# A change to a kernel

A Trainium2 kernel in raw Bass. Each change is traced through the code before it is run; then its result is given, and at the end why.

## The inputs

The reference program's inputs, by name, type and shape:

~~~text
x: float32 [32, 56, 256]
ctx_2048: float32 [32, 1500, 256]
mask_BxS2_ik0: int32 [32, 1500]
g_xattn: float32 [1]
g_ffn: float32 [1]
L0_xattn_Wq: float32 [256, 256]
L0_xattn_bq: float32 [256]
L0_xattn_Wk: float32 [256, 256]
L0_xattn_bk: float32 [256]
L0_xattn_Wv: float32 [256, 256]
L0_xattn_bv: float32 [256]
L0_xattn_Wo: float32 [256, 256]
L0_xattn_bo: float32 [256]
L0_xattn_ln_gamma: float32 [256]
L0_xattn_ln_beta: float32 [256]
L0_xattn_residual_scale: float32 []
L0_ffn_w_router: float32 [256, 8]
L0_ffn_w_fc: float32 [8, 256, 256]
L0_ffn_w_proj: float32 [8, 256, 256]
~~~

## The kernel

This version passes the check below. Parts that the changes do not touch are left out, as marked.

~~~python
import concourse.bass as bass
from concourse import mybir
from contextlib import ExitStack
B, S, D, T = 32, 56, 256, 1500
NH, HD = 16, 16
P = 128
KD = D // P
TC = 125
GC = 4
TG = TC * GC
NG = T // TG
NC = NG * GC
TOK = B * S
NT = TOK // P
NP = B // 2
PW = 2 * S
PG = 2 * NG
PC = 2 * NC
RT = 12
ST = 4
HS = NH // ST
HW = HS * HD
NE = 8
FT = 256
NF = TOK // FT
VW = HD + 1
PB = 4
UN = PC // 2
NW = 2 * NE
NB = 4
CST = (P, P, NE, HS, KD, KD)
EPS = 1e-5
EXP_HI = 5.184705528587072e21
EXP_LO = 1.9287498479639178e-22
BIG = 3.0e38
FAR = 1.0e30
SCALE = HD ** -0.5
RES_SCALE_MAX = 0.3
def gated_cross_attention_moe(nc, a, x1_dram, out):
    fp32, fp32r, i32 = mybir.dt.float32, mybir.dt.float32r, mybir.dt.int32
    ALU = mybir.AluOpType
    ACT = mybir.ActivationFunctionType
    AX = mybir.AxisListType
    with ExitStack() as ctx:
        def sem(name):
            return ctx.enter_context(nc.semaphore(name))
        def sb(name, shape, dt=fp32, scope=ctx):
            return scope.enter_context(nc.sbuf_tensor(name, shape, dt))
        def plain(ap):
            return ap.bitcast(fp32)
        def wait(eng, s, value):
            if not isinstance(value, int) or value > 0:
                eng.wait_ge(s, value)
        def step(f, e):
            return f * NE + e if isinstance(f, int) else None
        yT_hi = sb("yT_hi", [P, KD, TOK], fp32r)
        yT_lo = sb("yT_lo", [P, KD, TOK], fp32r)
# ... lines 58 to 86 left out
        att = ExitStack()
        wk_hi = sb("wk_hi", [P, KD, D], fp32r, scope=att)
        wk_lo = sb("wk_lo", [P, KD, D], fp32r, scope=att)
        wv_hi = sb("wv_hi", [P, KD, D], fp32r, scope=att)
        wv_lo = sb("wv_lo", [P, KD, D], fp32r, scope=att)
        wq = sb("wq", [P, KD, D], scope=att)
        m_bias = sb("m_bias", [P, B * NC], scope=att)
        xnT = sb("xnT", [P, KD, PW], scope=att)
        qT = sb("qT", [P, KD, PW], scope=att)
        raw = sb("raw", [P, 2, KD, TG], scope=att)
        c_hi = sb("c_hi", [P, 2, KD, TG], fp32r, scope=att)
        c_lo = sb("c_lo", [P, 2, KD, TG], fp32r, scope=att)
        kh = sb("kh", [P, 2, KD, TG], fp32r, scope=att)
        kl = sb("kl", [P, 2, KD, TG], fp32r, scope=att)
        vst = sb("vst", [P, 2, GC, NH, VW], scope=att)
        q_rnd = sb("q_rnd", [P, KD, S], fp32r, scope=att)
# ... lines 103 to 130 left out
        sc_ps = ctx.enter_context(nc.psum_tensor("sc_ps", [P, 4, 512], fp32))
        k_ps = ctx.enter_context(nc.psum_tensor("k_ps", [P, KD, 512], fp32))
        v_ps = ctx.enter_context(nc.psum_tensor("v_ps", [P, 512], fp32))
        o_ps = ctx.enter_context(nc.psum_tensor("o_ps", [P, 512], fp32))
        side_ps = k_ps[:, 0, :]
        logit_ps = [k_ps[:, 1, :], o_ps[:, :]]
        first_side = sc_ps[:, 0, :]
        first_v = [v_ps[:, :], sc_ps[:, 3, :]]
        cst_in = sem("cst_in")
        row_in = sem("row_in")
        mask_in = sem("mask_in")
        wk_in = sem("wk_in")
        wq_in = sem("wq_in")
        wv_in = sem("wv_in")
        wo_in = sem("wo_in")
        ones_done = sem("ones_done")
        o_clear = sem("o_clear")
        whi_done = sem("whi_done")
        wlo_done = sem("wlo_done")
        m_ready = sem("m_ready")
        tanh_done = sem("tanh_done")
        scale_done = sem("scale_done")
        wr_split = sem("wr_split")
        raw_in = [sem(f"raw_in{i}") for i in range(2)]
        ctx_hi = sem("ctx_hi")
        ctx_split = sem("ctx_split")
        kproj_done = sem("kproj_done")
        vproj_done = sem("vproj_done")
        k_hi = sem("k_hi")
        k_lo = sem("k_lo")
        v_evac = sem("v_evac")
        q_step = sem("q_step")
        q_ready = sem("q_ready")
        scores_done = sem("scores_done")
        exp_done = sem("exp_done")
        clip_done = sem("clip_done")
        pv_done = sem("pv_done")
        o_evac = sem("o_evac")
        sum_split = sem("sum_split")
        sel_done = sem("sel_done")
        xq_in = sem("xq_in")
        xn_done = sem("xn_done")
        xt_done = sem("xt_done")
        xT_done = sem("xT_done")
        qp_done = sem("qp_done")
        qT_done = sem("qT_done")
        xr_in = sem("xr_in")
        xb_done = sem("xb_done")
        sum_done = sem("sum_done")
        sum_evac = sem("sum_evac")
# ... lines 181 to 212 left out
        def bcast(ap, n):
            return ap.partition_broadcast(n)
        @block.sync
        def _(sp):
            sp.dma_start(raw[:, 0, :, :], a["ctxT"][0]).then_inc(raw_in[0], 16)
            sp.dma_start(cst[:, :], a["cst"]).then_inc(cst_in, 16)
            sp.dma_start(wv[:, :, :], a["wv"]).then_inc(wv_in, 16)
            sp.dma_start(mask_i[0:TC, :], a["mask"]).then_inc(mask_in, 16)
            sp.dma_start(raw[:, 1, :, :], a["ctxT"][1]).then_inc(raw_in[1], 16)
            sp.dma_start(wr[:, :, :], a["wr"]).then_inc(wr_split, 16)
            sp.dma_start(wo[:, :, :], a["wo"]).then_inc(wo_in, 16)
            def load_group(n, s):
                wait(sp, ctx_split, KD * (n - 1))
                sp.dma_start(raw[:, s, :, :], a["ctxT"][bass.ds(n, 1)].squeeze(0)).then_inc(raw_in[s], 16)
            def pack(i):
                sp.wait_ge(norm_done, i + 1)
                for q in range(ST):
                    sp.dma_start(rec[q * 32 + HD:q * 32 + 2 * HD, 0:ST:2, :],
                                 rec[q * 32:q * 32 + HD, 1:ST:2, :]).then_inc(packed, 16)
            for n in range(2, PG):
                load_group(n, n % 2)
            for q in range(PG):
                load_group(PG + q, q % 2)
            with sp.Fori(2, NP) as i:
                for q in range(PG):
                    load_group(i * PG + q, q % 2)
                    if q == 0:
                        pack(i - 2)
            pack(NP - 2)
            sp.wait_ge(pv_done, B * NC)
            for part, (t0, t1, pairs) in enumerate(((0, 2, NP - 1), (2, RT, NP - 1), (RT, NT, NP))):
                sp.wait_ge(x1_out, 16 * pairs)
                sp.dma_start(acc[:, t0:t1, :], x1_dram[t0 * P:t1 * P, :].rearrange("(t p) d -> p t d", p=P))\
                    .then_inc(acc_in[part], 16)
                if part == 0:
                    pack(NP - 1)
            for f in range(NF):
# ... lines 250 to 253 left out
        def _(pool):
# ... lines 255 to 257 left out
            def inv_std(ln, i):
                pool.wait_ge(var_done[ln], i + 1)
                pool.tensor_tensor(rstd[ln][0:PW, :], var_e[ln][0:PW, :], mhalf[0:PW, :], ALU.pow)\
                    .then_inc(rstd_done[ln], 1)
            def x_plus_beta(i):
                pool.wait_ge(xr_in, 16 * i + 16)
                pool.tensor_tensor(xr[0:PW, :], xr[0:PW, :], bet[0:PW, :], ALU.add).then_inc(xb_done, 1)
            def expert_lo(i):
                pool.wait_ge(wehi_done, i + 1)
                pool.tensor_tensor(we_lo[:, bass.ds(i, 1), :, :].squeeze(1), w_raw[:, :, :],
                                   plain(we_hi[:, bass.ds(i, 1), :, :].squeeze(1)), ALU.subtract).then_inc(welo_done, 1)
            def pair(i, first=False, final=False):
                expert_lo(i)
                if not final:
                    inv_std(0, i + 1)
                if not first:
                    x_plus_beta(i - 1)
                    inv_std(1, i - 1)
                    inv_std(2, i - 1)
            inv_std(0, 0)
            pool.wait_ge(scale_done, 4)
            pair(0, first=True)
            with pool.Fori(1, NP - 1) as i:
                pair(i)
            pair(NP - 1, final=True)
            def h_low(f):
                for e in range(NE):
                    u = f * NE + e
                    at = step(f, e)
                    pool.wait_ge(hhi_done, u + 1)
                    pool.tensor_tensor(h_lo[:, e % NB, :, :], h_sq[:, e % 2, :, :], plain(h_hi[:, e % NB, :, :]),
                                       ALU.subtract).then_inc(hlo_done, 1)
                    if at == 5:
                        x_plus_beta(NP - 1)
                        inv_std(1, NP - 1)
                    if at == 6:
                        inv_std(2, NP - 1)
# ... lines 295 to 298 left out
        def _(pe):
            def mm3(ps, w_h, w_l, m_h, m_l, first, last):
                pe.matmul(ps, w_h, m_h, start=first, stop=False)
                pe.matmul(ps, w_h, m_l, start=False, stop=False)
                return pe.matmul(ps, w_l, m_h, start=False, stop=last)
            def k_proj(n, m, s, side=None):
                if m == 0:
                    pe.wait_ge(ctx_split, KD * (n + 1))
                if side:
                    wait(pe, *side)
                wait(pe, k_lo, KD * (n - 1) + m + 1)
                ws = slice(m * P, (m + 1) * P)
                for k in range(KD):
                    last = mm3(k_ps[:, m, 0:TG], wk_hi[:, k, ws], wk_lo[:, k, ws], c_hi[:, s, k, :], c_lo[:, s, k, :],
                               k == 0, k == KD - 1)
                last.then_inc(kproj_done, 1)
            def v_proj(n, half, s):
                v_bank = first_v[half] if isinstance(n, int) and n == 0 else v_ps
                if v_bank is v_ps:
                    wait(pe, v_evac, 2 * n + half)
                for j in range(2):
                    cs = slice((2 * half + j) * TC, (2 * half + j + 1) * TC)
                    for k in range(KD):
                        last = mm3(v_bank[0:TC, j * D:(j + 1) * D], c_hi[:, s, k, cs], c_lo[:, s, k, cs],
                                   wv_hi[:, k, :], wv_lo[:, k, :], k == 0, k == KD - 1)
                last.then_inc(vproj_done, 1)
            def scores(i, c):
                n = i * PC + c
                b, g = c // NC, c // GC
                if c % NC == 0:
                    pe.wait_ge(q_ready, 4 * i + 2 * b + 2)
                if c % GC == 0:
                    pe.wait_ge(k_lo, KD * (i * PG + g + 1))
                wait(pe, exp_done, n - 1)
                cs = slice(c % GC * TC, (c % GC + 1) * TC)
                for m in range(KD):
                    for term, (k, q) in enumerate(((kh, q_hi), (kh, q_lo), (kl, q_hi))):
                        for r in range(2):
                            rows = slice(r * HW, (r + 1) * HW)
                            last = pe.matmul(sc_ps[0:TC, 2 * (c % 2) + r, m * HS * S:(m + 1) * HS * S],
                                             k[rows, g % 2, m, cs], q[rows, b, m, :, :], start=term == 0, stop=term == 2)
                last.then_inc(scores_done, 1)
            def pv(i, c):
                n = i * PC + c
                if c % NC == 0:
                    wait(pe, o_evac, 2 * i + c // NC)
                if c % 2 == 0:
                    pe.wait_ge(v_evac, i * UN + c // 2 + 1)
                    pe.wait_ge(clip_done, n + 2)
                for h in range(NH):
                    col, q = divmod(h, ST)
                    at = (h // HS % 2 * KD + h // (2 * HS)) * HS + h % HS
                    last = pe.matmul(o_ps[q * 32:q * 32 + VW, col * S:(col + 1) * S], vst[0:TC, c // GC % 2, c % GC, h, :],
                                     prob[0:TC, c % PB, at * S:(at + 1) * S], start=(c % NC == 0 and col == 0),
                                     stop=(c % NC == NC - 1), skip_group_check=True)
                last.then_inc(pv_done, 1)
            def x_transpose(i, bank=side_ps):
                pe.wait_ge(xn_done, i + 1)
                for k in range(KD):
                    last = pe.transpose(bank[:, k * PW:(k + 1) * PW], xn[0:PW, k * P:(k + 1) * P], ident[0:PW, 0:PW])
                last.then_inc(xt_done, 1)
            def q_proj(i, bank=side_ps):
                pe.wait_ge(xT_done, i + 1)
                for m in range(KD):
                    for k in range(KD):
                        last = pe.matmul(bank[:, m * PW:(m + 1) * PW], wq[:, k, m * P:(m + 1) * P], xnT[:, k, :],
                                         start=(k == 0), stop=(k == KD - 1))
                last.then_inc(qp_done, 1)
            def spread_sums(i):
                pe.wait_ge(sum_split, 4 * i + 4)
                pe.matmul(side_ps[:, 0:ST * PW], sumsel_r[:, :], sum_hi[:, :, :], start=True, stop=False)
                pe.matmul(side_ps[:, 0:ST * PW], sumsel_r[:, :], sum_lo[:, :, :], start=False, stop=True).then_inc(sum_done, 1)
            def out_proj(i):
                pe.wait_ge(packed, 16 * ST * (i + 1))
                for k in range(KD):
                    last = pe.matmul(side_ps[0:PW, 0:D], rec[:, 2 * k, :], wo[:, k, :], start=(k == 0), stop=(k == KD - 1))
                last.then_inc(op_done, 1)
            def y_transpose(i):
                pe.wait_ge(y_done, i + 1)
                for k in range(KD):
                    last = pe.transpose(side_ps[:, k * PW:(k + 1) * PW], dlt[0:PW, k * P:(k + 1) * P], ident[0:PW, 0:PW])
                last.then_inc(yt_done, 1)
            def router(part, t):
                ts = slice(t * P, (t + 1) * P)
                both = logit_ps[part][:, t * 2 * NE:(t + 1) * 2 * NE]
                pe.matmul(both, yT_hi[:, 0, ts], wr_2[:, 0, :, :], start=True, stop=False, skip_group_check=True)
                for k in range(KD):
                    pe.matmul(both[:, 0:NE], yT_lo[:, k, ts], wr_2[:, k, 0, :], start=False, stop=False, skip_group_check=True)
                pe.matmul(both, yT_hi[:, 1, ts], wr_2[:, 1, :, :], start=False, stop=True, skip_group_check=True)\
                    .then_inc(lg_done, 1)
            def pair(i, first=False, final=False):
                freed = {}
                if not first:
                    freed.update({0: (ylo_done, i), 2: (sum_evac, i), 8: (dlt_evac, i)})
                if not final:
                    freed.update({4: (xT_done, i + 2), 6: (qT_done, i + 2)})
                for u in range(UN):
                    q, half = divmod(u, 2)
                    n = i * PG + q + 1
                    more = not (final and q == PG - 1)
                    scores(i, 2 * u)
                    if first and u == 0:
                        pe.wait_ge(v_evac, 2)
                    scores(i, 2 * u + 1)
                    if more:
                        k_proj(n, half, (q + 1) % 2, freed.get(u))
                        v_proj(n, half, (q + 1) % 2)
                        if half == 1:
                            pe.wait_ge(k_lo, KD * n + 1)
                    if u == 1 and not first:
                        spread_sums(i - 1)
                    if u == 3 and not final:
                        x_transpose(i + 1)
                    if u == 5 and not final:
                        q_proj(i + 1)
                    if u == 7 and not first:
                        out_proj(i - 1)
                    if u == 10 and final:
                        pe.wait_ge(ylo_done, NP - 1)
                        pe.wait_ge(wr_split, 18)
                        pe.wait_ge(k_lo, KD * B * NG)
                        for t in range(RT):
                            router(0, t)
                    if u == 11 and not first:
                        y_transpose(i - 1)
                    if first and u == 1:
                        pe.wait_ge(o_clear, 1)
                    if not (first and u == 0):
                        for d in (2, 1):
                            pv(*((i, 2 * u - d) if u > 0 else (i - 1, PC - d)))
            pe.wait_ge(cst_in, 16)
            x_transpose(0, first_side)
            pe.wait_ge(wq_in, 16)
            q_proj(0, first_side)
            pe.wait_ge(wlo_done, 1)
            k_proj(0, 0, 0)
            k_proj(0, 1, 0)
            pe.wait_ge(wlo_done, 2)
            for half in range(2):
                v_proj(0, half, 0)
            pair(0, first=True)
            pe.wait_ge(wo_in, 16)
            pe.wait_ge(sel_done, 1)
            for i in range(1, NP - 1):
                pair(i)
            pair(NP - 1, final=True)
            def fc(f, e):
                u = f * NE + e
                wait(pe, relu_done, u - 1)
                for m in range(KD):
                    ws = slice(m * P, (m + 1) * P)
                    for k in range(KD):
                        last = mm3(sc_ps[:, e % 2, m * FT:(m + 1) * FT], we_hi[:, 2 * e, k, ws], we_lo[:, 2 * e, k, ws],
                                   yT_hi[:, k, bass.ds(f * FT, FT)], yT_lo[:, k, bass.ds(f * FT, FT)], k == 0, k == KD - 1)
                last.then_inc(fc_done, 1)
            def proj(f, e):
                u = f * NE + e
                pe.wait_ge(hlo_done, u + 1)
                wait(pe, acc_done, 2 * u - 2)
                for t in range(2):
                    ts = slice(t * P, (t + 1) * P)
                    for k in range(KD):
                        last = mm3(sc_ps[:, 2 + e % 2, t * D:(t + 1) * D], h_hi[:, e % NB, k, ts], h_lo[:, e % NB, k, ts],
                                   we_hi[:, 2 * e + 1, k, :], we_lo[:, 2 * e + 1, k, :], k == 0, k == KD - 1)
                last.then_inc(y2_done, 1)
            def experts(f, first=False):
                for e in range(NE):
# ... lines 466 to 477 left out
                    if at == 9:
                        y_transpose(NP - 1)
                    if at == 12:
                        pe.wait_ge(ylo_done, NP + 1)
                        for t in range(RT, NT):
                            router(1, t)
            pe.wait_ge(welo_done, NW)
            pe.wait_ge(exp_done, B * NC - 1)
            fc(0, 0)
            for d in (2, 1):
                pv(NP - 1, PC - d)
            experts(0, first=True)
            experts(1)
            with pe.Fori(2, NF) as f:
                experts(f)
            proj(NF - 1, NE - 2)
            proj(NF - 1, NE - 1)
        @block.scalar
        def _(act):
            def k_hi_evac(n, m, s):
                act.wait_ge(kproj_done, KD * n + m + 1)
                if m == 0:
                    wait(act, scores_done, GC * (n - 1))
                act.activation(kh[:, s, m, :], k_ps[:, m, 0:TG], ACT.Identity, bias=bk[:, m:m + 1]).then_inc(k_hi, 1)
            def ctx_high(n, s, count):
                act.wait_ge(raw_in[s], 16 * count)
                wait(act, vproj_done, 2 * (n - 1))
                act.activation(c_hi[:, s, :, :], raw[:, s, :, :], ACT.Copy).then_inc(ctx_hi, 1)
            def exps(i, c):
                n = i * PC + c
                act.wait_ge(scores_done, n + 1)
                wait(act, pv_done, n - PB + 1)
                act.activation(prob[0:TC, c % PB, :].rearrange("p (c n) -> p c n", c=2),
                               sc_ps[0:TC, 2 * (c % 2):2 * (c % 2) + 2, 0:NH * S // 2], ACT.Exp,
                               scale=SCALE, bias=m_bias[0:TC, bass.ds(n, 1)]).then_inc(exp_done, 1)
            def x_transposed(i, bank=side_ps):
                act.wait_ge(xt_done, i + 1)
                wait(act, qp_done, i)
                act.activation(xnT[:, :, :], bank[:, 0:KD * PW].rearrange("p (k n) -> p k n", k=KD),
                               ACT.Copy).then_inc(xT_done, 1)
            def sums_spread(i):
                act.wait_ge(sum_done, i + 1)
                wait(act, op_done, i)
                act.activation(rec[:, :, :], side_ps[:, 0:ST * PW].rearrange("p (c n) -> p c n", c=ST),
                               ACT.Copy).then_inc(sum_evac, 1)
            def y_transposed(i):
                act.wait_ge(yt_done, i + 1)
                act.activation(yT_hi[:, :, bass.ds(i * PW, PW)], side_ps[:, 0:KD * PW].rearrange("p (k n) -> p k n", k=KD),
                               ACT.Copy).then_inc(yhi_done, 1)
            def load_matrix(i):
                wait(act, welo_done, i)
                act.dma_start(w_raw[:, :, :], a["we"][bass.ds(i, 1)].squeeze(0)).then_inc(wraw_in, 16)
            def expert_hi(i):
                act.wait_ge(wraw_in, 16 * i + 16)
                act.activation(we_hi[:, bass.ds(i, 1), :, :].squeeze(1), w_raw[:, :, :], ACT.Copy).then_inc(wehi_done, 1)
            def load_xq(i):
                wait(act, xn_done, i)
                act.dma_start(xq[0:PW, :], a["x"][bass.ds(i * PW, PW), :]).then_inc(xq_in, 16)
            def load_xr(i):
                wait(act, x1_done, i)
                act.dma_start(xr[0:PW, :], a["x"][bass.ds(i * PW, PW), :]).then_inc(xr_in, 16)
            def store_x1(i):
                act.wait_ge(x1_done, i + 1)
                act.dma_start(x1_dram[bass.ds(i * PW, PW), :], x1[0:PW, :]).then_inc(x1_out, 16)
            def second_of_two(part):
                cols = slice(0, RT) if part == 0 else slice(RT, NT)
                act.wait_ge(diff_done, part + 1)
                act.activation(e21[:, cols], e21[:, cols], ACT.Exp).then_inc(e21_done, 1)
            def pair(i, first=False, final=False):
                for u in range(UN):
                    q, half = divmod(u, 2)
                    if u == 0 and not final:
                        load_xq(i + 1)
                    if u == 10:
                        if not first:
                            store_x1(i - 1)
                        load_xr(i)
                        if not final:
                            load_matrix(i + 1)
                    if half == 0 and not (final and q >= PG - 2):
                        ctx_high(i * PG + q + 2, q % 2, i * NG + q // 2 + 2)
                    exps(i, 2 * u)
                    exps(i, 2 * u + 1)
                    if not (final and q == PG - 1):
                        k_hi_evac(i * PG + q + 1, half, (q + 1) % 2)
                    if u == 1:
                        if not first:
                            sums_spread(i - 1)
                        expert_hi(i)
                    if u == 3 and not final:
                        x_transposed(i + 1)
                    if u == 11 and not first:
                        y_transposed(i - 1)
                    if u == 11 and final:
                        second_of_two(0)
            act.dma_start(xq[0:PW, :], a["x"][0:PW, :]).then_inc(xq_in, 16)
            act.dma_start(wk[:, :, :], a["wk"]).then_inc(wk_in, 16)
            act.dma_start(wq[:, :, :], a["wq"]).then_inc(wq_in, 16)
            act.dma_start(rowv[:, :], bcast(a["rows"], P)).then_inc(row_in, 16)
            ctx_high(0, 0, 1)
            x_transposed(0, first_side)
            for src, dst, arrived in ((wk, wk_hi, wk_in), (wv, wv_hi, wv_in)):
                act.wait_ge(arrived, 16)
                act.activation(dst[:, :, :], src[:, :, :], ACT.Copy).then_inc(whi_done, 1)
            ctx_high(1, 1, 1)
            act.wait_ge(row_in, 16)
            act.activation(tg[:, :], gates[:, 0:2], ACT.Tanh).then_inc(tanh_done, 1)
            load_matrix(0)
            act.wait_ge(cst_in, 16)
            for m in range(KD):
                k_hi_evac(0, m, 0)
            act.wait_ge(m_ready, 1)
            pair(0, first=True)
            with act.Fori(1, NP - 1) as i:
                pair(i)
            pair(NP - 1, final=True)
            def hidden(f, first=False):
                for e in range(NE):
# ... lines 596 to 606 left out
                    if at == 0:
                        sums_spread(NP - 1)
                    if at == 7:
                        store_x1(NP - 1)
                    if at == 9:
                        y_transposed(NP - 1)
                    if at == 15:
                        second_of_two(1)
            hidden(0, first=True)
            hidden(1)
            with act.Fori(2, NF) as f:
# ... lines 618 to 620 left out
        def _(dve):
            seq = [0]
            def then(ins):
                seq[0] += 1
                ins.then_inc(dve_seq, 1)
                dve.wait_ge(dve_seq, seq[0])
            def statistics(ln, i, src):
                dve.bn_stats(st6[ln][0:PW, :], src[0:PW, :]).then_inc(ln_step[ln], 1)
                dve.wait_ge(ln_step[ln], 2 * i + 1)
                dve.memset(held[ln][:, :], 0.0)
                dve.bn_aggr(mv[ln][0:PW, :], st6[ln][0:PW, :]).then_inc(ln_step[ln], 1)
                dve.wait_ge(ln_step[ln], 2 * i + 2)
                dve.tensor_scalar(var_e[ln][0:PW, :], mv[ln][0:PW, 1:2], EPS, None, ALU.add).then_inc(var_done[ln], 1)
            def normalised(ln, i, dst, src):
                dve.wait_ge(rstd_done[ln], i + 1)
                return dve.tensor_scalar(dst[0:PW, :], src[0:PW, :], mv[ln][0:PW, 0:1], rstd[ln][0:PW, :],
                                         ALU.subtract, ALU.mult)
            def k_lo_evac(n, m, s):
                dve.wait_ge(k_hi, KD * n + m + 1)
                dve.scalar_tensor_tensor(kl[:, s, m, :], k_ps[:, m, 0:TG], bk[:, m:m + 1], plain(kh[:, s, m, :]),
                                         ALU.add, ALU.subtract).then_inc(k_lo, 1)
            def ctx_low(n, k, s):
                dve.wait_ge(ctx_hi, n + 1)
                dve.tensor_tensor(c_lo[:, s, k, :], raw[:, s, k, :], plain(c_hi[:, s, k, :]), ALU.subtract)\
                    .then_inc(ctx_split, 1)
            def v_evac_step(n, half, s):
                v_bank = first_v[half] if isinstance(n, int) and n == 0 else v_ps
                dve.wait_ge(vproj_done, 2 * n + half + 1)
                wait(dve, pv_done, (n - 2) * GC + 2 * half + 2)
                shape = [TC, 2, NH, HD]
                dve.tensor_tensor(vst[0:TC, s, 2 * half:2 * half + 2, :, 0:HD],
                                  v_bank[0:TC, :].rearrange("p (j h d) -> p j h d", j=2, h=NH),
                                  bv[0:TC, :].rearrange("p (h d) -> p h d", h=NH).unsqueeze(1).to_broadcast(shape),
                                  ALU.add).then_inc(v_evac, 1)
            def q_evac(i, bank=side_ps):
                dve.wait_ge(qp_done, i + 1)
                wait(dve, q_step, 4 * i)
                dve.tensor_tensor(qT[:, :, :], bank[:, 0:KD * PW].rearrange("p (m n) -> p m n", m=KD),
                                  bq[:, :].unsqueeze(2).to_broadcast([P, KD, PW]), ALU.add).then_inc(qT_done, 1)
            def q_split(i, b):
                n = 2 * i + b
                src = qT[:, :, b * S:(b + 1) * S]
                dve.wait_ge(qT_done, i + 1)
                wait(dve, q_ready, 2 * n)
                dve.tensor_copy(q_rnd[:, :, :], src).then_inc(q_step, 1)
                dve.wait_ge(q_step, 2 * n + 1)
                dve.tensor_tensor(q_rem[:, :, :], src, plain(q_rnd[:, :, :]), ALU.subtract).then_inc(q_step, 1)
            def q_high(i, b):
                n = 2 * i + b
                dve.wait_ge(q_step, 2 * n + 2)
                wait(dve, scores_done, NC * (n - 1))
                q_diagonal(q_hi, b, plain(q_rnd[:, :, :]))
            def q_low(i, b):
                dve.wait_ge(q_step, 2 * (2 * i + b) + 2)
                q_diagonal(q_lo, b, q_rem[:, :, :])
            def q_diagonal(dst, b, part):
                shape = [P, KD, HS, S]
                dve.tensor_tensor(dst[:, b, :, :, :], part.unsqueeze(2).to_broadcast(shape),
                                  hmask[:, :].unsqueeze(1).unsqueeze(3).to_broadcast(shape), ALU.mult).then_inc(q_ready, 1)
            def o_evac_step(i, b):
                dve.wait_ge(pv_done, NC * (2 * i + b + 1))
                if b == 0:
                    wait(dve, norm_done, i)
                dve.tensor_copy(ctxo[:, :, b * S:(b + 1) * S],
                                o_ps[:, 0:ST * S].rearrange("p (c n) -> p c n", c=ST)).then_inc(o_evac, 1)
            def sums_split(i, b):
                n, cols = 2 * i + b, slice(b * S, (b + 1) * S)
                dve.wait_ge(o_evac, n + 1)
                wait(dve, sum_done, i)
                dve.tensor_copy(sum_hi[:, :, cols], ctxo[:, :, cols]).then_inc(sum_split, 1)
                dve.wait_ge(sum_split, 2 * n + 1)
                dve.tensor_tensor(sum_lo[:, :, cols], ctxo[:, :, cols], plain(sum_hi[:, :, cols]),
                                  ALU.subtract).then_inc(sum_split, 1)
            def inverse(i, col):
                dve.wait_ge(sum_evac, i + 1)
                dve.reciprocal(rec[:, col, :], rec[:, col, :]).then_inc(rec_done, 1)
            def divide(i):
                dve.wait_ge(rec_done, ST * (i + 1))
                dve.tensor_tensor(rec[:, :, :], ctxo[:, :, :], rec[:, :, :], ALU.mult).then_inc(norm_done, 1)
            def delta(i):
                dve.wait_ge(op_done, i + 1)
                dve.scalar_tensor_tensor(dlt[0:PW, :], side_ps[0:PW, 0:D], rs[0:PW, 0:1], bo[0:PW, :],
                                         ALU.mult, ALU.add).then_inc(dlt_evac, 1)
            def delta_statistics(i):
                dve.wait_ge(dlt_evac, i + 1)
                statistics(1, i, dlt)
            def x_after(i):
                normalised(1, i, dlt, dlt).then_inc(x1_step, 1)
                dve.wait_ge(x1_step, 2 * i + 1)
                dve.tensor_tensor(dlt[0:PW, :], dlt[0:PW, :], gam[0:PW, :], ALU.mult).then_inc(x1_step, 1)
                dve.wait_ge(x1_step, 2 * i + 2)
                dve.wait_ge(xb_done, i + 1)
                wait(dve, x1_out, 16 * i)
                dve.tensor_tensor(x1[0:PW, :], dlt[0:PW, :], xr[0:PW, :], ALU.add).then_inc(x1_done, 1)
            def x_after_statistics(i):
                dve.wait_ge(x1_done, i + 1)
                statistics(2, i, x1)
            def y_low(i):
                dve.wait_ge(yhi_done, i + 1)
                dve.tensor_tensor(yT_lo[:, :, bass.ds(i * PW, PW)], side_ps[:, 0:KD * PW].rearrange("p (k n) -> p k n", k=KD),
                                  plain(yT_hi[:, :, bass.ds(i * PW, PW)]), ALU.subtract).then_inc(ylo_done, 1)
            def route_parts(part):
                t0, t1 = (0, RT) if part == 0 else (RT, NT)
                shape = [P, t1 - t0, NE]
                revs = rev_e[:, :].unsqueeze(1).to_broadcast(shape)
                return t0, t1, revs, (lambda b: b[:, t0:t1].unsqueeze(2).to_broadcast(shape))
            def route_largest(part, top, pick):
                t0, t1, revs, over_e = route_parts(part)
                lg, ht = logit[:, t0:t1, :], hit[:, t0:t1, :]
                if top is top1:
                    dve.wait_ge(lg_done, t1)
                    both = logit_ps[part][:, t0 * 2 * NE:t1 * 2 * NE].rearrange("p (t r e) -> p t r e", r=2, e=NE)
                    then(dve.tensor_copy(lg, both[:, :, 0, :]))
                    then(dve.tensor_tensor(lg, lg, both[:, :, 1, :], ALU.add))
                else:
                    then(dve.scalar_tensor_tensor(lg, pick1[:, t0:t1, :], -BIG, lg, ALU.mult, ALU.add))
                then(dve.tensor_reduce(top[:, t0:t1], lg, AX.X, ALU.max))
# ... lines 738 to 741 left out
                if top is top2:
                    dve.tensor_tensor(e21[:, t0:t1], top2[:, t0:t1], top1[:, t0:t1], ALU.subtract).then_inc(diff_done, 1)
            def route_weights(part):
                t0, t1, _, over_e = route_parts(part)
                p1, p2 = pick1[:, t0:t1, :], pick2[:, t0:t1, :]
                dve.wait_ge(e21_done, part + 1)
                then(dve.tensor_scalar(pr2[:, t0:t1], e21[:, t0:t1], 1.0, None, ALU.add))
                then(dve.reciprocal(pr1[:, t0:t1], pr2[:, t0:t1]))
                then(dve.tensor_scalar(pr1[:, t0:t1], pr1[:, t0:t1], tg[:, 1:2], None, ALU.mult))
                then(dve.tensor_tensor(pr2[:, t0:t1], pr1[:, t0:t1], e21[:, t0:t1], ALU.mult))
                dve.tensor_tensor(p1, p1, over_e(pr1), ALU.mult)
                then(dve.tensor_tensor(p2, p2, over_e(pr2), ALU.mult))
                then(dve.tensor_tensor(w_tok[:, t0:t1, :], p1, p2, ALU.add))
            def clip(i, c):
                dve.wait_ge(exp_done, i * PC + c + 1)
                p = prob[0:TC, c % PB, :]
                dve.tensor_scalar(p, p, EXP_LO, EXP_HI, ALU.max, ALU.min).then_inc(clip_done, 1)
            def pair(i, first=False, final=False):
                for u in range(UN):
                    q, half = divmod(u, 2)
                    before_clips(i, u, first, final)
                    if not (final and q >= PG - 2):
                        ctx_low(i * PG + q + 2, half, q % 2)
                    clip(i, 2 * u)
                    clip(i, 2 * u + 1)
                    if not (final and q == PG - 1):
                        k_lo_evac(i * PG + q + 1, half, (q + 1) % 2)
                        v_evac_step(i * PG + q + 1, half, (q + 1) % 2)
                if not first:
                    y_low(i - 1)
            def before_clips(i, u, first, final):
                if u == 0:
                    q_split(i, 1)
                if u == 1:
                    if not first:
                        o_evac_step(i - 1, 1)
                        sums_split(i - 1, 1)
                    q_high(i, 1)
                if u == 2:
                    if not final:
                        dve.wait_ge(xq_in, 16 * (i + 2))
                        statistics(0, i + 1, xq)
                    q_low(i, 1)
                    if not first:
                        inverse(i - 1, 0)
                if u == 3:
                    if not final:
                        normalised(0, i + 1, xn, xq).then_inc(xn_done, 1)
                    if not first:
                        inverse(i - 1, 1)
                if u == 4 and not first:
                    inverse(i - 1, 2)
                    inverse(i - 1, 3)
                if u == 5 and not first:
                    divide(i - 1)
                if u == 6 and not final:
                    q_evac(i + 1)
                    q_split(i + 1, 0)
                if u == 7:
                    o_evac_step(i, 0)
                    sums_split(i, 0)
                    if not final:
                        q_high(i + 1, 0)
                if u == 8:
                    if not first:
                        delta(i - 1)
                        delta_statistics(i - 1)
                    if not final:
                        q_low(i + 1, 0)
                if u == 9 and not first:
                    x_after(i - 1)
                    x_after_statistics(i - 1)
                if u == 10 and not first:
                    normalised(2, i - 1, dlt, x1).then_inc(y_done, 1)
                if final and u == 11:
                    route_largest(0, top1, pick1)
                    route_largest(0, top2, pick2)
            dve.wait_ge(xq_in, 16)
            statistics(0, 0, xq)
            normalised(0, 0, xn, xq).then_inc(xn_done, 1)
            ctx_low(0, 0, 0)
            ctx_low(0, 1, 0)
            for i, (src, hi, lo) in enumerate(((wk, wk_hi, wk_lo), (wv, wv_hi, wv_lo))):
                dve.wait_ge(whi_done, i + 1)
                dve.tensor_tensor(lo[:, :, :], src[:, :, :], plain(hi[:, :, :]), ALU.subtract).then_inc(wlo_done, 1)
            dve.wait_ge(cst_in, 16)
            q_evac(0, first_side)
            q_split(0, 0)
            q_high(0, 0)
            q_low(0, 0)
            dve.wait_ge(mask_in, 16)
            dve.tensor_scalar(m_bias[0:TC, :], mask_i[0:TC, :], 0.5, -FAR, ALU.is_le, ALU.mult).then_inc(m_ready, 1)
            dve.wait_ge(row_in, 16)
            dve.wait_ge(ones_done, 2)
            dve.tensor_copy(sumsel_r[:, :], sumsel[:, :]).then_inc(sel_done, 1)
            for m in range(KD):
                k_lo_evac(0, m, 0)
            for half in range(2):
                v_evac_step(0, half, 0)
            dve.memset(o_ps[:, :], 0.0).then_inc(o_clear, 1)
            dve.memset(held[0][:, :], 0.0).then_inc(ylo_done, 1)
# ... lines 843 to 847 left out
            for t, by in ((bo, rs[:, 0:1]), (gam, tg[:, 0:1]), (bet, tg[:, 0:1])):
                dve.tensor_scalar(t[:, :], t[:, :], by, None, ALU.mult).then_inc(scale_done, 1)
            dve.wait_ge(wr_split, 16)
            dve.tensor_copy(wr_2[:, :, 0, :], wr[:, :, :]).then_inc(wr_split, 1)
            dve.wait_ge(wr_split, 17)
            dve.tensor_tensor(wr_2[:, :, 1, :], wr[:, :, :], plain(wr_2[:, :, 0, :]), ALU.subtract).then_inc(wr_split, 1)
            dve.wait_ge(scale_done, 4)
            pair(0, first=True)
            with dve.Fori(1, NP - 1) as i:
                pair(i)
            pair(NP - 1, final=True)
            def accumulate(f, e):
                u = f * NE + e
                dve.wait_ge(y2_done, u + 1)
                for t in range(2):
                    tile = f * 2 + t
                    if e > 0:
                        dve.wait_ge(acc_done, 2 * u - 1 + t)
                    total = acc[:, bass.ds(tile, 1), :].squeeze(1)
                    dve.scalar_tensor_tensor(total, sc_ps[:, 2 + e % 2, t * D:(t + 1) * D],
                                             w_tok[:, bass.ds(tile, 1), e], total, ALU.mult, ALU.add).then_inc(acc_done, 1)
# ... lines 869 to 881 left out
            def beside_experts(at):
# ... lines 883 to 893 left out
                if at == 5:
                    delta(NP - 1)
                    delta_statistics(NP - 1)
                if at == 6:
# ... lines 898 to 902 left out
                if at == 10:
                    y_low(NP - 1)
                if at == 13:
                    route_largest(1, top1, pick1)
# ... lines 907 to 917 left out
def kernel(x, ctx_2048, mask_BxS2_ik0, g_xattn, g_ffn, L0_xattn_Wq, L0_xattn_bq, L0_xattn_Wk, L0_xattn_bk,
# ... lines 919 to 923 left out
    def rows(w):
        w = np.asarray(w)
        w = w.reshape(w.shape[:-2] + (KD, P, w.shape[-1]))
        return np.ascontiguousarray(np.moveaxis(w, -3, -2))
    def row(v):
        return np.ascontiguousarray(np.asarray(v).reshape(1, -1))
# ... lines 930 to 932 left out
    arrays = {
# ... lines 934 to 941 left out
        "cst": np.ascontiguousarray(np.concatenate([
            np.eye(P, dtype=np.float32),
            (r[:, None] == r[None, :] // 32 * 32 + HD).astype(np.float32),
            np.tile(NE - np.arange(NE, dtype=np.float32), (P, 1)),
# ... lines 946 to 949 left out
    args = {k: nc.dram_tensor(f"in_{k}", v.shape, mybir.dt.from_np(v.dtype), kind="ExternalInput").ap()
            for k, v in arrays.items()}
    out = nc.dram_tensor("out_y", (P, NT, D), mybir.dt.float32, kind="ExternalOutput").ap()
    x1_dram = nc.dram_tensor("x1_scratch", (TOK, D), mybir.dt.float32, kind="Internal").ap()
# ... lines 954 to 958 left out
~~~

## The check

Each version is built for the chip and then run in the instruction-level simulator with its race detector on. The run must end, and the outputs must be finite and agree with the reference within bounds. A version can fail by a data race, a semaphore race, a deadlock, NaN or inf, wrong values, a read of memory that it has not written, or a refusal by the build. The simulator fills memory that was never written with NaN and refuses most reads of bytes that still belong to an earlier tile.

## Change 1, to the kernel above

~~~diff
--- before.py
+++ after.py
@@ -322,6 +322,36 @@
                         last = mm3(v_bank[0:TC, j * D:(j + 1) * D], c_hi[:, s, k, cs], c_lo[:, s, k, cs],
                                    wv_hi[:, k, :], wv_lo[:, k, :], k == 0, k == KD - 1)
                 last.then_inc(vproj_done, 1)
+            def kv_terms(s, k):
+                return ((wk_hi, c_hi[:, s, k, :]), (wk_hi, c_lo[:, s, k, :]), (wk_lo, c_hi[:, s, k, :])), \
+                       ((c_hi[:, s, k, :], wv_hi), (c_hi[:, s, k, :], wv_lo), (c_lo[:, s, k, :], wv_hi))
+            def kv_part(n, half, s, part, side=None):
+                if part == 0:
+                    if half == 0:
+                        pe.wait_ge(ctx_split, KD * (n + 1))
+                    if side:
+                        wait(pe, *side)
+                    wait(pe, k_lo, KD * (n - 1) + half + 1)
+                    wait(pe, v_evac, 2 * n + half)
+                k_rows = slice(part * HW, (part + 1) * HW)
+                v_rows = slice((1 - part) * HW, (2 - part) * HW)
+                ws = slice(half * P, (half + 1) * P)
+                for k in range(KD):
+                    k_terms, v_terms = kv_terms(s, k)
+                    for t in range(3):
+                        begin, end = part == 0 and k == 0 and t == 0, part == 1 and k == KD - 1 and t == 2
+                        w, c_m = k_terms[t]
+                        c_s, w_m = v_terms[t]
+                        for j in range(2):
+                            cs = slice((2 * half + j) * TC, (2 * half + j + 1) * TC)
+                            v_last = pe.matmul(v_ps[0:TC, j * D:(j + 1) * D], c_s[v_rows, cs], w_m[v_rows, k, :],
+                                               start=begin and j == 0, stop=end, skip_group_check=True)
+                            if j == 0:
+                                k_last = pe.matmul(k_ps[:, half, 0:TG], w[k_rows, k, ws], c_m[k_rows, :],
+                                                   start=begin, stop=end)
+                if part == 1:
+                    k_last.then_inc(kproj_done, 1)
+                    v_last.then_inc(vproj_done, 1)
             def scores(i, c):
                 n = i * PC + c
                 b, g = c // NC, c // GC
@@ -396,13 +426,8 @@
                     q, half = divmod(u, 2)
                     n = i * PG + q + 1
                     more = not (final and q == PG - 1)
-                    scores(i, 2 * u)
-                    if first and u == 0:
-                        pe.wait_ge(v_evac, 2)
-                    scores(i, 2 * u + 1)
                     if more:
-                        k_proj(n, half, (q + 1) % 2, freed.get(u))
-                        v_proj(n, half, (q + 1) % 2)
+                        kv_part(n, half, (q + 1) % 2, 0, freed.get(u))
                         if half == 1:
                             pe.wait_ge(k_lo, KD * n + 1)
                     if u == 1 and not first:
@@ -413,14 +438,20 @@
                         q_proj(i + 1)
                     if u == 7 and not first:
                         out_proj(i - 1)
+                    if u == 11 and not first:
+                        y_transpose(i - 1)
+                    scores(i, 2 * u)
+                    if more:
+                        kv_part(n, half, (q + 1) % 2, 1)
+                    if first and u == 0:
+                        pe.wait_ge(v_evac, 2)
+                    scores(i, 2 * u + 1)
                     if u == 10 and final:
                         pe.wait_ge(ylo_done, NP - 1)
                         pe.wait_ge(wr_split, 18)
                         pe.wait_ge(k_lo, KD * B * NG)
                         for t in range(RT):
                             router(0, t)
-                    if u == 11 and not first:
-                        y_transpose(i - 1)
                     if first and u == 1:
                         pe.wait_ge(o_clear, 1)
                     if not (first and u == 0):
@@ -501,6 +532,7 @@
                 act.activation(kh[:, s, m, :], k_ps[:, m, 0:TG], ACT.Identity, bias=bk[:, m:m + 1]).then_inc(k_hi, 1)
             def ctx_high(n, s, count):
                 act.wait_ge(raw_in[s], 16 * count)
+                wait(act, kproj_done, KD * (n - 1))
                 wait(act, vproj_done, 2 * (n - 1))
                 act.activation(c_hi[:, s, :, :], raw[:, s, :, :], ACT.Copy).then_inc(ctx_hi, 1)
             def exps(i, c):
@@ -557,17 +589,17 @@
                     if half == 0 and not (final and q >= PG - 2):
                         ctx_high(i * PG + q + 2, q % 2, i * NG + q // 2 + 2)
                     exps(i, 2 * u)
-                    exps(i, 2 * u + 1)
-                    if not (final and q == PG - 1):
-                        k_hi_evac(i * PG + q + 1, half, (q + 1) % 2)
-                    if u == 1:
-                        if not first:
-                            sums_spread(i - 1)
-                        expert_hi(i)
+                    if u == 1 and not first:
+                        sums_spread(i - 1)
                     if u == 3 and not final:
                         x_transposed(i + 1)
                     if u == 11 and not first:
                         y_transposed(i - 1)
+                    if not (final and q == PG - 1):
+                        k_hi_evac(i * PG + q + 1, half, (q + 1) % 2)
+                    exps(i, 2 * u + 1)
+                    if u == 1:
+                        expert_hi(i)
                     if u == 11 and final:
                         second_of_two(0)
             act.dma_start(xq[0:PW, :], a["x"][0:PW, :]).then_inc(xq_in, 16)
@@ -763,12 +795,12 @@
                     if not (final and q >= PG - 2):
                         ctx_low(i * PG + q + 2, half, q % 2)
                     clip(i, 2 * u)
+                    if u == 11 and not first:
+                        y_low(i - 1)
+                    if not (final and q == PG - 1):
+                        v_evac_step(i * PG + q + 1, half, (q + 1) % 2)
+                        k_lo_evac(i * PG + q + 1, half, (q + 1) % 2)
                     clip(i, 2 * u + 1)
-                    if not (final and q == PG - 1):
-                        k_lo_evac(i * PG + q + 1, half, (q + 1) % 2)
-                        v_evac_step(i * PG + q + 1, half, (q + 1) % 2)
-                if not first:
-                    y_low(i - 1)
             def before_clips(i, u, first, final):
                 if u == 0:
                     q_split(i, 1)
@@ -794,9 +826,12 @@
                     inverse(i - 1, 3)
                 if u == 5 and not first:
                     divide(i - 1)
+                if u == 5 and not final:
+                    q_evac(i + 1)
                 if u == 6 and not final:
-                    q_evac(i + 1)
                     q_split(i + 1, 0)
+                if u == 7 and not first:
+                    delta(i - 1)
                 if u == 7:
                     o_evac_step(i, 0)
                     sums_split(i, 0)
@@ -804,7 +839,6 @@
                         q_high(i + 1, 0)
                 if u == 8:
                     if not first:
-                        delta(i - 1)
                         delta_statistics(i - 1)
                     if not final:
                         q_low(i + 1, 0)
~~~

### Trace

1. Hunks in order.
- H1 adds `kv_terms` and `kv_part`: K and V projection interleaved, contraction split into 64-row halves (`HW` = 64), writing `k_ps[:, half]` and `v_ps`; increments `kproj_done` and `vproj_done` at part 1.
- H2 reorders PE `pair`: part 0, side work, `scores(2u)`, part 1, `scores(2u+1)`; `y_transpose` moves before `scores`.
- H3 adds a `kproj_done` wait to `ctx_high`.
- H4 (ScalarE): side evacuations, then `k_hi_evac`, sit between the two `exps`.
- H5 (VectorE): `y_low`, `v_evac_step`, `k_lo_evac` sit between the clips.
- H6: `q_evac` moves to u=5 and `delta` to u=7, both in `before_clips`.

2. Operands and flags in `kv_part`. Stationary and moving operands share `k_rows` or `v_rows`, so both start at partition 0 or both at 64. Part 0 takes K rows 0:64 and V rows 64:128; part 1 swaps them, so the full contraction is covered. In `v_ps`, `start=begin and j == 0` clears the bits of the bank once; j=1 writes columns 256:512 with bits clear and overwrites, which is the first idiom of the Trainium skill's page "PSUM — Partial Sum Buffer". The values close, provided nothing else touches the banks between the parts.

3. Does anything touch `k_ps[:, 0]` between the parts? `side_ps = k_ps[:, 0, :]`. Side matmuls sit at odd u, where half=1 and the open K group is in bank 1. They follow `pe.wait_ge(k_lo, KD * n + 1)`, the evacuation of bank 0. No `start` lands on an open group.

4. Row tiles on one bank. Inside a part K and V use different row tiles and different banks. Across parts `v_ps` is written from rows 64:128 and later from rows 0:64. The PSUM page warns that different row tiles cannot write one bank at the same time. Between the two parts stands `scores(i, 2*u)`, twelve matmuls over both row halves, with no semaphore wait on part 0 itself. After `scores`, whose last matmul uses rows 64:128, part 1 begins with V on rows 0:64. This stays a possible conflict report, not settled by the printed lines; it would arise from u=0 on.

5. First trips, pair 0, u=0, n=1, half 0. Waits: `ctx_split` ≥ 4, `k_lo` ≥ 1, `v_evac` ≥ 2. The prologue VectorE gives `k_lo`=2 and `v_evac`=2. `ctx_split` is 2 after `ctx_low(0, ·)`; reaching 4 needs group 1, and lines 843 to 847 are left out. The old `k_proj(1, 0)` had the same wait after the scores; VectorE's `ctx_low(2, 0)` comes before `clip`, so no printed line makes the count depend on scores, apart from `ctx_hi` ≥ 3: `ctx_high(2)` needs `kproj_done` ≥ 2 and `vproj_done` ≥ 2, both from the prologue. In-loop `ctx_low` gives one increment per u, so group 1 has to come from elsewhere. Then `scores(0,0)`, part 1 (`kproj_done`=3, `vproj_done`=3), `scores(0,1)`. ScalarE: `exps(0)`, `k_hi_evac(1,0)` needs 3, met. VectorE `v_evac_step(1,0)` waits `pv_done` ≥ -4+2 = -2, skipped. This trip runs.

6. New dependency: part 0 of unit u needs `v_evac` ≥ 2n+half, the evacuation of unit u-1, before `scores(2u)`. That evacuation waits `pv_done` ≥ (n-2)·4+2·half+2. For u-1=3 (q=1, n=2, half 1): 4. PE has issued pv of chunks up to 2·3-1=5 by the end of u=3, giving 6. `pv` at u=3 needs `clip_done` ≥ 6, done in VectorE unit 2, and `v_evac` ≥ 3. No cycle here.

7. u=3, `x_transpose(i+1)` needs `xn_done`, from VectorE `before_clips` u=3, which needs `rstd_done[0]` from GpSimd and VectorE's end of unit 2: `clip(5)` needs `exps(5)`, `scores(5)`, issued in PE unit 2. Closed. ScalarE `x_transposed` after `exps(6)` precedes `k_hi_evac`, and PE unit 4 waits `xT_done`.

8. u=5, `q_evac(i+1)` in `before_clips` waits `qp_done` ≥ i+2. `q_proj` comes after part 0 of PE unit 5, whose waits are `k_lo` and `v_evac` of VectorE unit 4, plus `k_lo` ≥ KD·n+1, also unit 4. Part 0 with half=1 has no `ctx_split` wait. No cycle. Does `q_evac` overwrite `qT` too early? It waits `q_step` ≥ 4(i+1), reached by `q_split(i,1)` at u=0. Closed.

9. u=7, `delta(i-1)` waits `op_done`; `out_proj` waits `packed`, which needs `norm_done` from `divide` at u=5. SP issues `pack(i-2)` in its iteration i after `load_group(6i)`, so `pack(j)` follows the load of group 6j+12, which waits `ctx_split` ≥ 2(6j+11), complete through group 6j+10. With j=i-1 that is group 6i+4, split by VectorE pair i at q=2, u=4 and 5, before u=7. Closed. `delta` writes `dlt`, last read by `y_transpose(i-2)`; VectorE waited `yhi_done` in `y_low`, which follows `yt_done`.

10. u=1 of pair i≥1. PE: part 0, then `spread_sums(i-1)` waits `sum_split` ≥ 4i, from VectorE `before_clips` u=1: `o_evac_step(i-1,1)` waits `pv_done` ≥ 24i. Those last pv of pair i-1 are issued at the end of PE unit 0 of pair i and need `clip_done` ≥ 24i, from the earlier pair. Closed. `q_high(i,1)` waits `scores_done` ≥ 24i, met. `sums_spread` writes `rec` after `op_done` ≥ i-1. Closed.

11. u=11: `y_transpose` needs `y_done` from VectorE u=10. ScalarE `y_transposed` follows `exps(22)`; `y_low` follows `clip(22)` and waits `yhi_done`. PE's next pair waits `ylo_done` ≥ i+1: one prologue increment plus `y_low(0..i-1)` gives i+1. In the final pair at u=11, `more` is false, so the `k_lo` wait is skipped; the last bank 0 evacuation was waited at u=9. The router at u=10 writes `k_ps[:, 1]` after `k_lo` ≥ 192, VectorE unit 9; `route_largest` needs `lg_done`, issued at u=10. Closed.

12. `kh` reuse. `k_hi_evac(n, m)` waits `scores_done` ≥ 4(n-1) at m=0, covering all chunks of group n-2, the earlier owner of the slot. `kl` follows through `k_hi`. `scores` of group g waits `k_lo` ≥ 2(g+1). Closed.

13. `c_hi` and `c_lo` reuse. `ctx_high(n)` waits both counters at 2(n-1). In part 1 the order at the end is V j=0, K, V j=1, and K and V j=1 each carry their own increment, so both readers of group n-2 are covered. In ScalarE unit u=2q this is PE unit 2q-1 part 1, issued already. `ctx_low` follows `ctx_hi`.

14. `sc_ps[:, 3]` as `first_v[1]`: part 0 at u=0 already waits `v_evac` ≥ 2. `exps(2u+1)` after `k_hi_evac`: `scores(n)` waits `exp_done` ≥ n-1, so `scores(2u+2)` needs `exps(2u)`, and `scores(2u+3)` needs `exps(2u+1)`, whose predecessor needs part 1 of unit u. No cycle. `prob` slots keep the `pv_done` wait.

15. Weighing. No deadlock cycle appeared in any unit traced, and the cross-engine accesses are closed by waits. The open item is step 4: one accumulation group in `v_ps` and in `k_ps[:, half]` written from two row tiles with no semaphore between them. Part 0 ends with V j=1 on rows 64:128 and K on rows 0:64; part 1 writes the same bytes from the other tile, and waits in `scores` name other engines only. In pair 0, `wait(pe, exp_done, n - 1)` is skipped at n=0, and `q_ready` and `k_lo` are met by prologue work, so nothing orders part 1 behind the completion of part 0. The PSUM page puts that synchronisation on software. A race or bank conflict report at u=0 is the likeliest failure; a pass remains plausible if the intervening matmuls count as order.

Verdict before the run: it fails with a data race (chance of passing: 42 in 100).

### Result

The version failed with a data race.

~~~text
PsumBankConflict: PSUM bank conflict (core 0): PE WRITE(v_ps) and the earlier PE WRITE(v_ps) both use PSUM bank 6, partitions 0-31, and nothing orders them: the earlier instruction is PE instruction #60 and engine PE is only synchronized with PE instructions through #42. PSUM collision: two Tensor Engine matmuls from different row tiles (stationary operands at SBUF partitions 64 and 0, tiling mode 64x128) write the same PSUM bank quadrant (partitions 0-124 and 0-124) without ordering. The PE array runs different row tiles of one tiling mode concurrently; on trn2 this is NRT error 1004 (PSUM_COLLISION) at 4 or more fp32 columns per matmul and silently wrong sums at 1-2 columns.
Prior Instruction I-376 :  PE Matmult out=[dt.float32@v_ps_set+256:[[512, 125], [1, 256]]] in=[dt.float32r@wv_hi_set+33024:[[512, 64], [1, 256]], dt.float32r@c_lo_set+129625:[[2000, 64], [1, 125]]] start_tensor_calc=False stop_tensor_calc=False tile_size=(64, 128) tile_position=(64, 0) 
Current Instruction I-391 :  PE Matmult out=[dt.float32@v_ps_set:[[512, 125], [1, 256]]] in=[dt.float32r@wv_hi_set:[[512, 64], [1, 256]], dt.float32r@c_hi_set+1000:[[2000, 64], [1, 125]]] start_tensor_calc=False stop_tensor_calc=False tile_size=(64, 128) tile_position=(0, 0) 
~~~

## Trying a fix

Step 4 found it: #60 is the last V matmul of part 0 on rows 64:128, I-391 the first of part 1 on rows 0:64. `k_ps[:, half]` has the mirrored conflict. One completion wait before part 1 must order both banks.

~~~diff
--- before.py
+++ after.py
@@ -157,4 +157,5 @@
         kproj_done = sem("kproj_done")
         vproj_done = sem("vproj_done")
+        part_done = sem("part_done")
         k_hi = sem("k_hi")
         k_lo = sem("k_lo")
@@ -334,4 +335,6 @@
                     wait(pe, k_lo, KD * (n - 1) + half + 1)
                     wait(pe, v_evac, 2 * n + half)
+                else:
+                    pe.wait_ge(part_done, 2 * n + half - 1)
                 k_rows = slice(part * HW, (part + 1) * HW)
                 v_rows = slice((1 - part) * HW, (2 - part) * HW)
@@ -353,4 +356,6 @@
                     k_last.then_inc(kproj_done, 1)
                     v_last.then_inc(vproj_done, 1)
+                else:
+                    v_last.then_inc(part_done, 1)
             def scores(i, c):
                 n = i * PC + c
~~~

The last V matmul of part 0 follows its K matmuls, so its increment covers both banks. The count starts at 1 for n=1, half=0 and rises once per unit. The increment precedes the wait in the same PE stream, so no cycle is added. Part 1 is ordered ahead of the next part 0 by `k_lo` and `v_evac`. The remaining risk is a second fault in the moved evacuations, hidden by this early report. Chance of passing: 85 in 100.

The patched version passed the check.

The run confirms that one PE wait on part 0's completion closes the reported `v_ps` conflict; the patched version was not run on a chip. `k_ps[:, half]` was never reported, and its cover by the same `part_done` count follows from issue order. The patch removes the reported conflict and keeps the 64-row halves and the new order. It gives up any overlap of part 0's tail with part 1.

## Why change 1 failed

The rule comes from the message and from the Trainium skill's page "PSUM — Partial Sum Buffer": different row tiles may not write one bank at once, and software must synchronise them. Before the change, the `mm3` calls of the projections used all 128 rows, and `scores` gives each row tile its own bank.

Harm on a chip is not settled: an overlap gives error 1004, but twelve `scores` matmuls stand between the pair and matmuls start in program order (not run).

The trace in hindsight. Steps 4 and 15 decided it, with the right bank, row tiles and trip (pair 0, u=0). The result settles step 15's doubt: the intervening `scores` matmuls do not count as order for the check.

Step 8 is false in "`k_lo` and `v_evac` of VectorE unit 4": part 0's own `k_lo` wait is 2·2+1+1 = 6 in pair 0, met by unit 3. The waits for 7 on `v_evac` and `k_lo` are unit 4, so the conclusion stands.

Step 9 is false for the final pair: `pack(NP - 2)` stands after the loop, and there is no group 96. It follows the load of group 95, whose wait for `ctx_split` ≥ 188 needs groups through 93, split at q=1, so the conclusion stands there too.

Step 5 rested on left-out lines for group 1's `ctx_split`.

Step 15 also named `k_ps[:, half]`, written from two row tiles. The run did not report it; the patched version orders it with the same `part_done` wait.

To carry over. When a change makes matmuls from different row tiles of one tiling mode write the same PSUM bank and quadrant, as 64-row halves of one contraction do, check that a semaphore wait, direct or through another engine, or an explicit drain orders the later tile's write after the completion of the earlier tile's last matmul. The increment may sit on that matmul or on one issued after it. Matmuls issued in between did not count as that order for the check.
